# A change to a kernel

A Trainium2 kernel in raw Bass. Each change is traced through the code before it is run; then its result is given, and at the end why.

## The inputs

From the reference program:

~~~python
kernel_name = 'mk_adj_resnorm_d1_adj_r2_1f7e69'
_drawn_inputs = setup_inputs
def setup_inputs(seed: int=0):
    np.random.seed(seed)
    _w = jnp.asarray
    def _rec_inputs():
        import jax
        import jax.numpy as jnp
        _gk = jax.random.key(seed)
        x = -0.0001071 + 1.001 * jax.random.normal(jax.random.fold_in(_gk, 1), (8, 1500, 64), jnp.float32)
        _w = (1.0 + jnp.arange(1500, dtype=jnp.float32)) ** (-0.5)
        _w = _w / _w.mean()
        _pij = jnp.clip(0.0106667 * _w[:, None] * _w[None, :], 0.0, 1.0)
        _a = jax.random.uniform(jax.random.fold_in(_gk, 2), (8, 1500, 1500)) < _pij
        _af = _a.astype(jnp.float32)
        adj = _af
        return (x, adj)
    x, adj = _rec_inputs()
    def _L0_gnn_setup():
        import jax, jax.numpy as jnp
        import numpy as np
        B, N, F = (2, 1500, 64)
        H, OUT, ATT = (4, 16, 16)
        DENSITY = 0.01
        key = jax.random.key(seed)
        ks = jax.random.split(key, 6)
        h = jax.random.normal(ks[0], (B, N, F), dtype=jnp.float32)
        a = (jax.random.uniform(ks[1], (B, N, N)) < DENSITY).astype(jnp.float32)
        glorot = lambda k, shape: jax.random.uniform(k, shape, jnp.float32, -1.0, 1.0) * jnp.sqrt(6.0 / (shape[-2] + shape[-1]))
        kernel = glorot(ks[2], (H, F, OUT))
        attention_kernel = glorot(ks[3], (H, F, ATT))
        attention_kernel_2 = glorot(ks[4], (H, F, ATT))
        bias = jax.random.normal(ks[5], (1, 1, H, OUT), dtype=jnp.float32) * 0.01
        return {'h': h, 'a': a, 'kernel': kernel, 'attention_kernel': attention_kernel, 'attention_kernel_2': attention_kernel_2, 'bias': bias}
    _L0_gnn_all = _L0_gnn_setup()
    _L0_gnn_in = {k: v for k, v in _L0_gnn_all.items() if k in ('kernel', 'attention_kernel', 'attention_kernel_2', 'bias')}
    del _L0_gnn_all
    return {'x': x, 'adj': adj, 'L0_gnn_kernel': _L0_gnn_in['kernel'], 'L0_gnn_attention_kernel': _L0_gnn_in['attention_kernel'], 'L0_gnn_attention_kernel_2': _L0_gnn_in['attention_kernel_2'], 'L0_gnn_bias': _L0_gnn_in['bias']}
def setup_inputs(seed=0):
    import zlib
    import numpy as np
    out = dict(_drawn_inputs(seed))
    spreads = {}
    factors = {'L0_gnn_bias': 7.56}
    for name, (base, spread) in spreads.items():
        noise = np.random.default_rng([zlib.crc32(name.encode()), seed]).standard_normal(out[name].shape)
        drawn = base * np.exp(spread * noise) if base else spread * noise
        out[name] = jnp.asarray(drawn.astype(out[name].dtype))
    for name, factor in factors.items():
        out[name] = (out[name] * factor).astype(out[name].dtype)
    return out
~~~

## The kernel

This version passes the check below. Parts that the changes do not touch are left out, as marked.

~~~python
from contextlib import ExitStack
import concourse.bass as bass
from concourse import mybir
F32 = mybir.dt.float32
BF16 = mybir.dt.bfloat16
I16 = mybir.dt.int16
I32 = mybir.dt.int32
ALU = mybir.AluOpType
ACT = mybir.ActivationFunctionType
AX_X = mybir.AxisListType.X
P = 128
B, N, F, H, D = 8, 1500, 64, 4, 16
NT = 12
NPAD = NT * P
TAIL = N - (NT - 1) * P
SJ = 4
NS = NT // SJ
W = SJ * P
WIDTH = (W, W, N - 2 * W)
HF = H * D
OW = 32
STEP = 1
UNITS = H // STEP
SV = NT * UNITS
VB = NS * SV
GB = NS * NT
BUFS = 6 // STEP
PROBS = 4
BIG = 2.0 ** 100
GAIN = 4.0
LOW = 0.05
EPS = 1e-5
EDGE_BITS, NO_EDGE_BITS = 16512.0, -4992.0
FLOOR = 2.0 ** -40
SELF_PART = (0, 0, 1, 1, 0, 2)
OTHER_PART = (0, 1, 0, 1, 2, 0)
KR = D * len(SELF_PART)
SAFE = 60.0
ROOT_STEPS = 3
ROOT = 3 + 3 * ROOT_STEPS
NEWTON = NS + ROOT - 1
SPLITS = 6 * NS
MAXIMA = NT * H
PARTS = 7
CONSTS = 4
STACK_DMAS = 2 * len(SELF_PART)
TAIL_CUT = 80
EDGE_INCS = (16 * NS, 16 * NS, 16 * NS, 16 * (NS + 1))
TURNS = 16 * SJ
XT_ROUNDS = 2
PROJ_ROUNDS = XT_ROUNDS + NS
VALS_ROUNDS = PROJ_ROUNDS + 2
PREP_ROUNDS = VALS_ROUNDS + 2
ROUNDS = PREP_ROUNDS + NS
VALUES_LAG = 2
LIFT_LAG = 3
ORDER = (("s", 0), ("l", 0), ("s", 1), ("l", 1), ("s", 2), ("l", 2), ("s", 3), ("l", 3), ("v", 0))
PREP_AT = [36, 40, 74, 78, 82, 86, 90, 120, 124]
OUT_AT = 13
NUMER_AT = 4
FINISH_AT = (None, 16, 19, 22, 25, 28, 31, 34, 45)
ROOT_AT = 46
ROOT_EVERY = 4
_USES = [n for _, n in sorted([(v, n) for n, v in enumerate(PREP_AT)]
                              + [(SV * k + OUT_AT, -1 - k) for k in range(NS)])]
PREP_PLACE = [1 + _USES.index(k) for k in range(PREP_ROUNDS)]
OUT_PLACE = [1 + _USES.index(-1 - k) for k in range(NS)]
OUT_PLACE_LAST = [1, 2, 3]
def gat_layer(nc, x, adj, w_feat, w_self, w_other, bias, out):
    with ExitStack() as ctx:
        def sb(name, shape, dt):
            return ctx.enter_context(nc.sbuf_tensor(name, shape, dt))
        def sem(name):
            return ctx.enter_context(nc.semaphore(name))
        w_proj = sb("w_proj", [F, 2 * HF], F32)
        w_val = sb("w_val", [F, HF], F32)
        bias_rep = sb("bias_rep", [P, HF], F32)
        ident = sb("ident", [P, P], F32)
        head_sum = sb("head_sum", [P, OW], F32)
        x_sb = [sb(f"x_sb{p}", [P, NT, F], F32) for p in range(2)]
        xT = sb("xT", [F, NPAD], F32)
        proj = sb("proj", [P, NPAD], F32)
        rest = sb("rest", [P, NPAD], F32)
        parts = [sb(f"part{k}", [P, NPAD], BF16) for k in range(3)]
        self_st = [sb(f"self_st{p}", [KR + 3, H, NPAD], BF16) for p in range(2)]
        other_st = [sb(f"other_st{p}", [KR + 3, H, NPAD], BF16) for p in range(2)]
        vals = [sb(f"vals{p}", [P, NT, H, OW], F32) for p in range(2)]
        edges = [sb(f"edges{j}", [P, N], F32) for j in range(SJ)]
        mask = [sb(f"mask{j}", [P, NPAD], BF16) for j in range(SJ)]
# ... lines 90 to 108 left out
        parts_dram = nc.dram_tensor("parts_dram", (3, P, NPAD), BF16).ap()
        z = ctx.enter_context(nc.psum_tensor("z", [P, 6, 512], F32))
        numer = ctx.enter_context(nc.psum_tensor("numer", [P, 512], F32))
        misc = ctx.enter_context(nc.psum_tensor("misc", [P, 512], F32))
        weights_in = sem("weights_in")
        x_in = sem("x_in")
        edges_in = [sem(f"edges_in{j}") for j in range(SJ)]
        consts = sem("consts")
        misc_full = sem("misc_full")
        misc_free = sem("misc_free")
        splits = sem("splits")
        stacks_in = sem("stacks_in")
# ... lines 121 to 136 left out
        pads = sem("pads")
        x_pads = sem("x_pads")
        mask_pads = sem("mask_pads")
        ident_ready = sem("ident_ready")
        vals_init = sem("vals_init")
        parts_out = sem("parts_out")
# ... lines 143 to 151 left out
        shift_rows = sem("shift_rows")
        ones_rows = sem("ones_rows")
        stored = [sem(f"stored{p}") for p in range(2)]
        block = ctx.enter_context(nc.Block())
        def at(b, per, n):
            return b * per + n
        def use(b, n):
            return b * ROUNDS + (PREP_ROUNDS - 1 + n)
        def batches(batch):
            for b in range(B):
                batch(b, b % 2, first=b == 0, last=b == B - 1)
        @block.sync
        def _(sp):
            def load_x(b, buf):
                sp.dma_start(x_sb[buf][:, 0:NT - 1, :],
                             x[b, 0:(NT - 1) * P, :].rearrange("(j p) f -> p j f", p=P)).then_inc(x_in, 16)
                sp.dma_start(x_sb[buf][0:TAIL, NT - 1, :], x[b, (NT - 1) * P:N, :]).then_inc(x_in, 16)
            def load_edges(b, st, j):
                r0 = (st * SJ + j) * P
                if r0 + P <= N:
                    sp.dma_start(edges[j][:, :], adj[b, r0:r0 + P, :]).then_inc(edges_in[j], 16)
                else:
                    sp.dma_start(edges[j][0:TAIL_CUT, :], adj[b, r0:r0 + TAIL_CUT, :]).then_inc(edges_in[j], 16)
                    sp.dma_start(edges[j][TAIL_CUT:TAIL, :], adj[b, r0 + TAIL_CUT:N, :]).then_inc(edges_in[j], 16)
            def turn(par, st, j):
                rows = P if (st % NS * SJ + j + 1) * P <= N else 96
                sp.dma_start_transpose(maskT[(par + st) % 2][:, :, j * P:j * P + rows],
                                       mask[j][0:rows, :]).then_inc(mask_in, 16)
            def stack(buf, k, done, written):
                sp.wait_ge(splits, done + (NS, 4 * NS, 6 * NS)[k])
                sp.dma_start(parts_dram[k, :, :], parts[k][:, :]).then_inc(parts_out, 16)
                sp.wait_ge(parts_out, written + 16 * (k + 1))
                for g in range(len(SELF_PART)):
                    rows = slice(g * D, (g + 1) * D)
                    if SELF_PART[g] == k:
                        sp.dma_start(self_st[buf][rows, :, :],
                                     parts_dram[k, 0:HF, :].rearrange("(h d) n -> d h n", h=H)).then_inc(stacks_in, 16)
                    if OTHER_PART[g] == k:
                        sp.dma_start(other_st[buf][rows, :, :],
                                     parts_dram[k, HF:2 * HF, :].rearrange("(h d) n -> d h n", h=H)
                                     ).then_inc(stacks_in, 16)
            sp.sem_inc(stored[0], 32)
            sp.sem_inc(stored[1], 32)
            sp.wait_ge(x_pads, 2)
            load_x(0, 0)
            sp.dma_start(w_proj[:, 0:HF].rearrange("f (h d) -> f h d", h=H),
                         w_self.rearrange("h f d -> f h d")).then_inc(weights_in, 16)
            sp.dma_start(w_proj[:, HF:2 * HF].rearrange("f (h d) -> f h d", h=H),
                         w_other.rearrange("h f d -> f h d")).then_inc(weights_in, 16)
            sp.dma_start(w_val[:, :].rearrange("f (h d) -> f h d", h=H),
                         w_feat.rearrange("h f d -> f h d")).then_inc(weights_in, 16)
            sp.dma_start(bias_rep[:, :],
                         bias.rearrange("a b h d -> (a b) (h d)").broadcast_to([P, HF])).then_inc(weights_in, 16)
            for j in range(SJ):
                load_edges(0, 0, j)
            for k in range(3):
                stack(0, k, 0, 0)
            for j in range(SJ):
                sp.wait_ge(mask_made, j + 1)
                turn(0, 0, j)
                load_edges(0, 1, j)
            def large_scores(b, par):
                with sp.Fori(0, NT - 1) as t:
                    sp.wait_ge(big_read, at(b, MAXIMA, 2) + t * H)
                    sp.dma_start(rest[:, 0:N], adj[b, bass.ts(t, P), :]).then_inc(big_adj_in, 16)
                sp.wait_ge(big_read, at(b, MAXIMA, 2 + (NT - 1) * H))
                sp.dma_start(rest[0:TAIL, 0:N], adj[b, (NT - 1) * P:N, :]).then_inc(big_adj_in, 16)
                sp.wait_ge(big_parts, at(b, PARTS, PARTS))
                sp.wait_ge(shift_rows, b + 1)
                for k in range(3):
                    sp.dma_start(self_st[par][KR + k:KR + k + 1, :, :].rearrange("p h (j n) -> p (h j) n", n=P),
                                 max_part[k][:, :]).then_inc(shift_in, 16)
            def store(b, par):
                sp.wait_ge(normed, at(b, 1, 2))
                sp.dma_start(out[b, 0:(NT - 1) * P, :].rearrange("(j p) f -> p j f", p=P),
                             cent[par][:, 0:NT - 1, :]).then_inc(stored[par], 16)
                sp.dma_start(out[b, (NT - 1) * P:N, :], cent[par][0:TAIL, NT - 1, :]).then_inc(stored[par], 16)
            def batch(b, par, first=False, last=False):
                sp.wait_ge(safe_ready, at(b, 1, 1))
                small = sp.value_load(safe[par][0:1, 0:1], min_val=0, max_val=1)
                with sp.If(small == 0):
                    large_scores(b, par)
                with sp.Else():
                    sp.sem_inc(big_adj_in, 16 * NT)
                    sp.sem_inc(shift_in, 16 * 3)
                for st in range(NS):
                    if not (last and st == NS - 1):
                        for j in range(SJ):
                            if j == 0:
                                sp.wait_ge(masked, at(b, VB, st * SV))
                            sp.wait_ge(mask_made, at(b, NT, (st + 1) * SJ + j + 1))
                            turn(par, st + 1, j)
                            if st + 2 < NS:
                                load_edges(b, st + 2, j)
                            elif not last:
                                load_edges(b + 1, st + 2 - NS, j)
                    if st == 0 and not last:
                        sp.wait_ge(resid, at(b, NS, 1))
                        load_x(b + 1, 1 - par)
                    if st == 1 and not last:
                        for k in range(3):
                            stack(1 - par, k, at(b, SPLITS, SPLITS), at(b, 48, 48))
                if not first:
                    store(b - 1, 1 - par)
                if last:
                    store(b, par)
# ... lines 258 to 261 left out
        def _(pool):
            pool.sem_inc(normed, 1)
            pool.memset(ident[:, :], 0.0).then_inc(consts, 1)
            pool.wait_ge(consts, 1)
            pool.affine_select(out=ident[:, :], in_=ident[:, :], compare_op=ALU.not_equal, fill=1.0, base=0,
                               pattern=[[-1, P]], channel_multiplier=1).then_inc(ident_ready, 1)
            for j in range(SJ):
                pool.memset(mask[j][:, N:NPAD].bitcast(I16), NO_EDGE_BITS).then_inc(mask_pads, 1)
            def make_mask(b, st, j):
                i = st * SJ + j
                rows = P if (i % NT + 1) * P <= N else TAIL
                per = EDGE_INCS[j]
                pool.wait_ge(edges_in[j], at(b, per, per + 16 if st == NS else
                                             per if st == NS - 1 else 16 * (st + 1)))
                if i >= SJ:
                    pool.wait_ge(mask_in, at(b, NS * TURNS, st * TURNS))
                pool.tensor_scalar(mask[j][0:rows, 0:N].bitcast(I16), edges[j][0:rows, :],
                                   EDGE_BITS - NO_EDGE_BITS, NO_EDGE_BITS, ALU.mult, ALU.add).then_inc(mask_made, 1)
            pool.wait_ge(mask_pads, SJ)
            for j in range(SJ):
                make_mask(0, 0, j)
            pool.memset(head_sum[:, :], 1.0).then_inc(consts, 1)
            pool.wait_ge(consts, 2)
            pool.affine_select(out=head_sum[:, :], in_=head_sum[:, :], compare_op=ALU.is_ge, fill=0.0, base=0,
                               pattern=[[-D, OW]], channel_multiplier=1).then_inc(consts, 1)
            pool.wait_ge(consts, 3)
            pool.affine_select(out=head_sum[:, :], in_=head_sum[:, :], compare_op=ALU.is_ge, fill=0.0, base=D - 1,
                               pattern=[[D, OW]], channel_multiplier=-1).then_inc(consts, 1)
            pool.wait_ge(consts, CONSTS)
            for p in range(2):
                pool.memset(other_st[p][KR:KR + 3, :, :], 1.0).then_inc(ones_rows, 1)
                pool.wait_ge(ones_rows, p + 1)
            pool.memset(self_st[0][KR:KR + 3, :, :], 0.0).then_inc(shift_rows, 1)
            pool.wait_ge(shift_rows, 1)
            def split(k, n):
                cols = slice((k % NS) * W, (k % NS + 1) * W)
                step = k // NS
                if k >= NS:
                    pool.wait_ge(splits, n + k - NS + 1)
                if step in (0, 3, 5):
                    src, dst = ((proj, parts[0]), None, None, (rest, parts[1]), None, (rest, parts[2]))[step]
                    pool.tensor_scalar(dst[:, cols], src[:, cols], 1.0, 0.0, ALU.mult, ALU.add).then_inc(splits, 1)
                elif step == 1:
                    pool.tensor_tensor(rest[:, cols], proj[:, cols], parts[0][:, cols],
                                       ALU.subtract).then_inc(splits, 1)
                elif step == 4:
                    pool.tensor_tensor(rest[:, cols], rest[:, cols], parts[1][:, cols],
                                       ALU.subtract).then_inc(splits, 1)
                else:
                    pool.tensor_tensor(proj[:, cols], proj[:, cols], proj[:, cols], ALU.mult).then_inc(splits, 1)
            def center(b, par, st):
                buf = par if st >= 0 else 1 - par
                rows = cent[buf][:, st % NS * SJ:(st % NS + 1) * SJ, :]
                pool.wait_ge(mean_ready, at(b, NS, st + 1))
                if st == 0:
                    pool.wait_ge(stored[par], (b - par) * 16 + 32)
                pool.tensor_tensor(rows, yb[:, :, :], mean[:, :].unsqueeze(2).broadcast_to([P, SJ, HF]),
                                   ALU.subtract).then_inc(centered, 1)
                pool.wait_ge(centered, at(b, NS, st + 1))
                pool.tensor_tensor(sq[:, :, :], rows, rows, ALU.mult).then_inc(squared, 1)
            def scale_rows(b, par):
                pool.wait_ge(rstd_ready, at(b, 1, 1))
                pool.tensor_tensor(cent[par][:, :, :], cent[par][:, :, :],
                                   rstd[:, :].unsqueeze(2).broadcast_to([P, NT, HF]), ALU.mult).then_inc(normed, 1)
            def batch(b, par, first=False, last=False):
                for st in range(NS):
                    if not (last and st == NS - 1):
                        for j in range(SJ):
                            make_mask(b, st + 1, j)
                    if st == 0:
                        if not last:
                            pool.wait_ge(lifted, at(b, VB, 0))
                            pool.wait_ge(mask_made, at(b, NT, 2 * SJ))
                            pool.memset(self_st[1 - par][KR:KR + 3, :, :], 0.0).then_inc(shift_rows, 1)
                            pool.wait_ge(shift_rows, b + 2)
                        if not first:
                            center(b, par, -1)
                    elif st == 1:
                        if not last:
                            pool.wait_ge(parts_out, at(b, 48, 48))
                            for k in range(SPLITS):
                                if k < NS:
                                    pool.wait_ge(misc_free, use(b, PREP_PLACE[XT_ROUNDS + k]) + 1)
                                if k == 2 * NS:
                                    center(b, par, 0)
                                split(k, at(b, SPLITS, SPLITS))
                        else:
                            center(b, par, 0)
                    else:
                        if not first:
                            scale_rows(b - 1, 1 - par)
                        center(b, par, 1)
            batches(batch)
            center(B, 0, -1)
            scale_rows(B - 1, 1)
        @block.tensor
        def _(pe):
            def xT_round(buf, r, n):
                pe.wait_ge(misc_free, n)
                for k in range(3):
                    j = 6 * r + 2 * k
                    m = nc.tensor.transpose(misc[:, k * P:(k + 1) * P],
                                            x_sb[buf][:, j:j + 2, :].rearrange("p j f -> p (j f)"), ident[:, :])
                m.then_inc(misc_full, 1)
            def proj_round(r, n):
                pe.wait_ge(misc_free, n)
                nc.tensor.matmul(misc[:, 0:W], w_proj[:, :], xT[:, r * W:(r + 1) * W],
                                 start=True, stop=True).then_inc(misc_full, 1)
            def vals_round(r, n):
                pe.wait_ge(misc_free, n)
                for c in range(8 * r, min(8 * r + 8, NT)):
                    m = nc.tensor.matmul(misc[:, (c - 8 * r) * HF:(c - 8 * r + 1) * HF], xT[:, c * P:(c + 1) * P],
                                         w_val[:, :], start=True, stop=True)
                m.then_inc(misc_full, 1)
            def norms_round(r, n, split_done):
                pe.wait_ge(misc_free, n)
                if r == 0:
                    pe.wait_ge(splits, split_done - 3 * NS)
                    for k in range(NS):
                        m = nc.tensor.matmul(misc[k * OW:(k + 1) * OW, 0:W], head_sum[:, :],
                                             proj[:, k * W:(k + 1) * W], start=True, stop=True,
                                             skip_group_check=True)
                else:
                    m = nc.tensor.transpose(misc[:, 0:P], norm[:, :], ident[:, :])
                m.then_inc(misc_full, 1)
            def prep_round(buf, r, n, split_done):
                if r < XT_ROUNDS:
                    xT_round(buf, r, n)
                elif r < PROJ_ROUNDS:
                    proj_round(r - XT_ROUNDS, n)
                elif r < VALS_ROUNDS:
                    vals_round(r - PROJ_ROUNDS, n)
                else:
                    norms_round(r - VALS_ROUNDS, n, split_done)
            def out_round(n):
                pe.wait_ge(misc_free, n)
                for j in range(SJ):
                    m = nc.tensor.transpose(misc[:, j * P:(j + 1) * P], o_sb[:, j * P:(j + 1) * P], ident[:, :])
                m.then_inc(misc_full, 1)
            pe.wait_ge(ident_ready, 1)
            pe.wait_ge(x_in, 32)
            for r in range(PREP_ROUNDS):
                if r == XT_ROUNDS:
                    pe.wait_ge(weights_in, 64)
                if r == VALS_ROUNDS:
                    pe.wait_ge(consts, CONSTS)
                    pe.wait_ge(pads, 3)
                prep_round(0, r, r + 1, SPLITS)
            def scores(v, par, i, start):
                st, c, h = v // SV, v // UNITS % NT, v % UNITS * STEP + i
                rows = slice(0, KR if start else KR + 3)
                return nc.tensor.matmul(z[:, v % BUFS * STEP + i, 0:WIDTH[st]], other_st[par][rows, h, c * P:(c + 1) * P],
                                        self_st[par][rows, h, st * W:st * W + WIDTH[st]], start=start, stop=not start,
                                        skip_group_check=True)
            def score(v, b, par):
                pe.wait_ge(expd, at(b, VB, v + 1))
                for i in range(STEP):
                    m = scores(v, par, i, True)
                m.then_inc(scored, 1)
            def lift(v, b, par):
                pe.wait_ge(masked, at(b, VB, v + 1))
                for i in range(STEP):
                    m = scores(v, par, i, False)
                m.then_inc(lifted, 1)
# ... lines 426 to 444 left out
            def large_scores(b, par):
                pe.wait_ge(expd, at(b, VB, BUFS))
                with pe.Fori(0, NT) as t:
                    large_tile(b, par, t, t * H)
                pe.wait_ge(big_parts, at(b, PARTS, 3))
                nc.tensor.transpose(z[:, 0, 0:P], row_max[:, :], ident[:, :]).then_inc(big_turned, 1)
                pe.wait_ge(big_parts, at(b, PARTS, PARTS))
            def lift_before(v, b, par):
                if v >= LIFT_LAG:
                    lift(v - LIFT_LAG, b, par)
                elif b:
                    lift(VB + v - LIFT_LAG, b - 1, 1 - par)
            def batch(b, par, first=False, last=False):
                pe.wait_ge(stacks_in, at(b, 16 * STACK_DMAS, 16 * STACK_DMAS))
                pe.wait_ge(safe_ready, at(b, 1, 1))
                small = pe.value_load(safe[par][0:1, 0:1], min_val=0, max_val=1)
                with pe.If(small == 0):
                    for v in range(LIFT_LAG):
                        lift_before(v, b, par)
                    large_scores(b, par)
                    pe.wait_ge(shift_in, at(b, 16 * 3, 16 * 3))
                    for v in range(LIFT_LAG):
                        score(v, b, par)
                with pe.Else():
                    pe.sem_inc(big_scored, MAXIMA)
                    pe.sem_inc(big_turned, 1)
                    for v in range(LIFT_LAG):
                        score(v, b, par)
                        lift_before(v, b, par)
                pe.wait_ge(shift_rows, b + 1)
                pe.wait_ge(ones_rows, 2)
                for n in range(GB):
                    for op, i in ORDER:
                        v, g = n * UNITS + i, n - VALUES_LAG
                        if op == "s":
                            if v >= LIFT_LAG:
                                score(v, b, par)
                            if v in PREP_AT and not last:
                                r = PREP_AT.index(v)
                                if r == 0:
                                    pe.wait_ge(x_in, at(b, 32, 64))
                                prep_round(1 - par, r, use(b, PREP_PLACE[r]), at(b, SPLITS, 2 * SPLITS))
                            if v % SV == OUT_AT and not (first and v == OUT_AT):
                                k = v // SV
                                pe.wait_ge(numer_free, at(b, NS, k + 1))
                                out_round(use(b, (OUT_PLACE_LAST if last else OUT_PLACE)[k]))
                        elif op == "l":
                            if v >= LIFT_LAG:
                                lift_before(v, b, par)
                        elif g >= 0:
                            values(g, b, par)
                        elif not first:
                            values(GB + g, b - 1, 1 - par)
# ... lines 498 to 504 left out
        @block.scalar
        def _(act):
            act.sem_inc(expd, BUFS)
            act.sem_inc(misc_free, 1)
            act.sem_inc(numer_free, 1)
            def take(buf, r, n):
                act.wait_ge(misc_full, n)
                if r < XT_ROUNDS:
                    for k in range(2):
                        m = nc.scalar.copy(
                            xT[:, 6 * P * r:6 * P * (r + 1)].rearrange("f (j k n) -> f j k n", k=2, n=P)[:, :, k, :],
                            misc[k * F:(k + 1) * F, 0:3 * P].rearrange("f (j n) -> f j n", n=P))
                    m.then_inc(misc_free, 1)
                elif r < PROJ_ROUNDS:
                    s0 = (r - XT_ROUNDS) * W
                    nc.scalar.copy(proj[:, s0:s0 + W], misc[:, 0:W]).then_inc(misc_free, 1)
                else:
                    c0 = 8 * (r - PROJ_ROUNDS)
                    c1 = min(c0 + 8, NT)
                    nc.scalar.copy(vals[buf][:, c0:c1, :, 0:D],
                                   misc[:, 0:(c1 - c0) * HF].rearrange("p (c h d) -> p c h d", c=c1 - c0, h=H)
                                   ).then_inc(misc_free, 1)
            def numer_out(b, st):
                act.wait_ge(pv_done, at(b, GB, (st + 1) * NT + PROBS))
                nc.scalar.copy(o_sb[:, :], numer[:, 0:W]).then_inc(numer_free, 1)
            for r in range(VALS_ROUNDS):
                if r == PROJ_ROUNDS:
                    act.wait_ge(vals_init, 4)
                take(0, r, r + 1)
            def batch(b, par, first=False, last=False):
                for v in range(VB):
                    st, g = v // SV, v // UNITS
                    act.wait_ge(lifted, at(b, VB, v + 1))
                    if v % UNITS == 0:
                        act.wait_ge(pv_done, at(b, GB, g + 1))
                    nc.scalar.activation(probs[:, g % PROBS, v % UNITS * STEP:(v % UNITS + 1) * STEP, 0:WIDTH[st]],
                                         z[:, v % BUFS * STEP:(v % BUFS + 1) * STEP, 0:WIDTH[st]], ACT.Exp, scale=LOW
                                         ).then_inc(expd, 1)
                    if v % SV == NUMER_AT and not (first and st == 0):
                        numer_out(b, st - 1)
                    if v + LIFT_LAG in PREP_AT[:VALS_ROUNDS] and not last:
                        n = PREP_AT.index(v + LIFT_LAG)
                        take(1 - par, n, use(b, PREP_PLACE[n]))
            batches(batch)
            numer_out(B, -1)
        @block.vector
        def _(dve):
# ... lines 552 to 556 left out
            for p in range(2):
                dve.memset(vals[p][:, :, :, :], 0.0).then_inc(vals_init, 1)
                dve.wait_ge(vals_init, 2 * p + 1)
                dve.memset(vals[p][:, :, :, D:D + 1], 1.0).then_inc(vals_init, 1)
            for m in (norm, row_max, row_tmp):
                dve.memset(m[:, :], 0.0).then_inc(pads, 1)
            def split(k):
                cols = slice((k % NS) * W, (k % NS + 1) * W)
                step = k // NS
                if k >= NS:
                    dve.wait_ge(splits, k - NS + 1)
                if step in (0, 3, 5):
                    src, dst = ((proj, parts[0]), None, None, (rest, parts[1]), None, (rest, parts[2]))[step]
                    if step == 0:
                        dve.wait_ge(misc_free, XT_ROUNDS + k + 2)
                    nc.vector.tensor_copy(dst[:, cols], src[:, cols]).then_inc(splits, 1)
                elif step == 1:
                    nc.vector.tensor_tensor(rest[:, cols], proj[:, cols], parts[0][:, cols],
                                            ALU.subtract).then_inc(splits, 1)
                elif step == 4:
                    nc.vector.tensor_tensor(rest[:, cols], rest[:, cols], parts[1][:, cols],
                                            ALU.subtract).then_inc(splits, 1)
                else:
                    nc.vector.tensor_tensor(proj[:, cols], proj[:, cols], proj[:, cols], ALU.mult).then_inc(splits, 1)
            def norms(buf, r, n, flags):
                dve.wait_ge(misc_full, n)
                if r == 0:
                    nc.vector.reduce_max(norm[0:NS * OW, 0:1], misc[0:NS * OW, 0:W], axis=AX_X).then_inc(misc_free, 1)
                else:
                    nc.vector.reduce_max(flag_f[0:1, 0:2 * H],
                                         misc[0:1, 0:NS * OW].rearrange("p (k c) -> p c k", c=OW)[:, 0:2 * H, :],
                                         axis=AX_X).then_inc(misc_free, 1)
                    dve.wait_ge(misc_free, n + 1)
                    nc.vector.reduce_max(flag_f[0:1, 2 * H:2 * H + 2],
                                         flag_f[0:1, 0:2 * H].rearrange("p (k h) -> p k h", h=H),
                                         axis=AX_X).then_inc(flag, 1)
                    dve.wait_ge(flag, flags + 1)
                    nc.vector.tensor_tensor(flag_f[0:1, 2 * H + 2:2 * H + 3], flag_f[0:1, 2 * H:2 * H + 1],
                                            flag_f[0:1, 2 * H + 1:2 * H + 2], ALU.mult).then_inc(flag, 1)
                    dve.wait_ge(flag, flags + 2)
                    nc.vector.tensor_scalar(flag_f[0:1, 2 * H + 3:2 * H + 4], flag_f[0:1, 2 * H + 2:2 * H + 3],
                                            1.0 / 16, SAFE * SAFE, ALU.mult, ALU.is_le).then_inc(flag, 1)
                    dve.wait_ge(flag, flags + 3)
                    nc.vector.tensor_copy(safe[buf][0:1, 0:1], flag_f[0:1, 2 * H + 3:2 * H + 4]).then_inc(safe_ready, 1)
# ... lines 601 to 681 left out
            def inverse_root(step, b):
# ... lines 683 to 693 left out
                elif step % 3 == 0:
                    nc.vector.tensor_tensor(t, y, y, ALU.mult).then_inc(newton, 1)
                elif step % 3 == 1:
                    nc.vector.scalar_tensor_tensor(t, t, -0.5, v, ALU.mult, ALU.mult).then_inc(newton, 1)
                else:
                    nc.vector.scalar_tensor_tensor(y, t, 1.5, y, ALU.add, ALU.mult
                                                   ).then_inc(rstd_ready if step == ROOT - 1 else newton, 1)
            for k in range(SPLITS):
                split(k)
            for r in range(2):
                norms(0, r, VALS_ROUNDS + r + 1, 0)
            def batch(b, par, first=False, last=False):
                dve.wait_ge(safe_ready, at(b, 1, 1))
                small = dve.value_load(safe[par][0:1, 0:1], min_val=0, max_val=1)
                with dve.If(small == 0):
                    large_scores(b)
                with dve.Else():
                    dve.sem_inc(big_read, MAXIMA)
                    dve.sem_inc(big_max, MAXIMA + NT)
                    dve.sem_inc(big_parts, PARTS)
                for v in range(VB):
                    relu_mask(v, b, par)
                    if v - LIFT_LAG in PREP_AT[VALS_ROUNDS:] and not last:
                        n = PREP_AT.index(v - LIFT_LAG)
                        norms(1 - par, n - VALS_ROUNDS, use(b, PREP_PLACE[n]), at(b, 3, 3))
                    k = v // SV
                    if v % SV in FINISH_AT and not (first and k == 0):
                        finish(FINISH_AT.index(v % SV), k - 1, b, par,
                               use(b, (OUT_PLACE_LAST if last else OUT_PLACE)[k]))
                    if v - ROOT_AT in range(0, ROOT_EVERY * ROOT, ROOT_EVERY) and not first:
                        inverse_root((v - ROOT_AT) // ROOT_EVERY, b - 1)
# ... lines 725 to 729 left out
_INS = ["x", "adj", "L0_gnn_kernel", "L0_gnn_attention_kernel", "L0_gnn_attention_kernel_2", "L0_gnn_bias"]
def kernel(**inputs):
# ... lines 732 to 737 left out
    for name in _INS:
        a = _np.ascontiguousarray(inputs[name])
        arrays[f"in_{name}"] = a
        args.append(nc.dram_tensor(f"in_{name}", a.shape, _mybir.dt.from_np(a.dtype), kind="ExternalInput").ap())
    out = nc.dram_tensor("out", (B, N, F), F32, kind="ExternalOutput").ap()
# ... lines 743 to 746 left out
~~~

## The check

Each version is built for the chip and then run in the instruction-level simulator with its race detector on. The run must end, and the outputs must be finite and agree with the reference within bounds. A version can fail by a data race, a semaphore race, a deadlock, NaN or inf, wrong values, a read of memory that it has not written, or a refusal by the build. The simulator fills memory that was never written with NaN and refuses most reads of bytes that still belong to an earlier tile.

## Change 1, to the kernel above

~~~diff
--- before.py
+++ after.py
@@ -1,3 +1,4 @@
+import struct
 from contextlib import ExitStack
 import concourse.bass as bass
 from concourse import mybir
@@ -32,6 +33,7 @@
 EPS = 1e-5
 EDGE_BITS, NO_EDGE_BITS = 16512.0, -4992.0
 FLOOR = 2.0 ** -40
+ONES = struct.unpack("f", struct.pack("I", 0x3F803F80))[0]
 SELF_PART = (0, 0, 1, 1, 0, 2)
 OTHER_PART = (0, 1, 0, 1, 2, 0)
 KR = D * len(SELF_PART)
@@ -39,6 +41,7 @@
 ROOT_STEPS = 3
 ROOT = 3 + 3 * ROOT_STEPS
 NEWTON = NS + ROOT - 1
+WARM_UP = 12
 SPLITS = 6 * NS
 MAXIMA = NT * H
 PARTS = 7
@@ -111,6 +114,12 @@
         numer = ctx.enter_context(nc.psum_tensor("numer", [P, 512], F32))
         misc = ctx.enter_context(nc.psum_tensor("misc", [P, 512], F32))
         weights_in = sem("weights_in")
+        bias_in = sem("bias_in")
+        first_full = sem("first_full")
+        first_taken = sem("first_taken")
+        first_rest = sem("first_rest")
+        first_squares = sem("first_squares")
+        first_part = [sem(f"first_part{k}") for k in range(3)]
         x_in = sem("x_in")
         edges_in = [sem(f"edges_in{j}") for j in range(SJ)]
         consts = sem("consts")
@@ -194,21 +203,13 @@
             sp.sem_inc(stored[1], 32)
             sp.wait_ge(x_pads, 2)
             load_x(0, 0)
-            sp.dma_start(w_proj[:, 0:HF].rearrange("f (h d) -> f h d", h=H),
-                         w_self.rearrange("h f d -> f h d")).then_inc(weights_in, 16)
-            sp.dma_start(w_proj[:, HF:2 * HF].rearrange("f (h d) -> f h d", h=H),
-                         w_other.rearrange("h f d -> f h d")).then_inc(weights_in, 16)
-            sp.dma_start(w_val[:, :].rearrange("f (h d) -> f h d", h=H),
-                         w_feat.rearrange("h f d -> f h d")).then_inc(weights_in, 16)
-            sp.dma_start(bias_rep[:, :],
-                         bias.rearrange("a b h d -> (a b) (h d)").broadcast_to([P, HF])).then_inc(weights_in, 16)
             for j in range(SJ):
                 load_edges(0, 0, j)
-            for k in range(3):
-                stack(0, k, 0, 0)
             for j in range(SJ):
                 sp.wait_ge(mask_made, j + 1)
                 turn(0, 0, j)
+            sp.wait_ge(stacks_in, 16 * STACK_DMAS)
+            for j in range(SJ):
                 load_edges(0, 1, j)
             def large_scores(b, par):
                 with sp.Fori(0, NT - 1) as t:
@@ -265,8 +266,6 @@
             pool.wait_ge(consts, 1)
             pool.affine_select(out=ident[:, :], in_=ident[:, :], compare_op=ALU.not_equal, fill=1.0, base=0,
                                pattern=[[-1, P]], channel_multiplier=1).then_inc(ident_ready, 1)
-            for j in range(SJ):
-                pool.memset(mask[j][:, N:NPAD].bitcast(I16), NO_EDGE_BITS).then_inc(mask_pads, 1)
             def make_mask(b, st, j):
                 i = st * SJ + j
                 rows = P if (i % NT + 1) * P <= N else TAIL
@@ -277,9 +276,11 @@
                     pool.wait_ge(mask_in, at(b, NS * TURNS, st * TURNS))
                 pool.tensor_scalar(mask[j][0:rows, 0:N].bitcast(I16), edges[j][0:rows, :],
                                    EDGE_BITS - NO_EDGE_BITS, NO_EDGE_BITS, ALU.mult, ALU.add).then_inc(mask_made, 1)
-            pool.wait_ge(mask_pads, SJ)
-            for j in range(SJ):
-                make_mask(0, 0, j)
+            pool.wait_ge(ident_ready, 1)
+            pool.memset(other_st[0][KR:KR + 3, :, :].bitcast(F32), ONES).then_inc(ones_rows, 1)
+            pool.wait_ge(ones_rows, 1)
+            pool.memset(self_st[0][KR:KR + 3, :, :].bitcast(F32), 0.0).then_inc(shift_rows, 1)
+            pool.wait_ge(shift_rows, 1)
             pool.memset(head_sum[:, :], 1.0).then_inc(consts, 1)
             pool.wait_ge(consts, 2)
             pool.affine_select(out=head_sum[:, :], in_=head_sum[:, :], compare_op=ALU.is_ge, fill=0.0, base=0,
@@ -287,12 +288,11 @@
             pool.wait_ge(consts, 3)
             pool.affine_select(out=head_sum[:, :], in_=head_sum[:, :], compare_op=ALU.is_ge, fill=0.0, base=D - 1,
                                pattern=[[D, OW]], channel_multiplier=-1).then_inc(consts, 1)
-            pool.wait_ge(consts, CONSTS)
-            for p in range(2):
-                pool.memset(other_st[p][KR:KR + 3, :, :], 1.0).then_inc(ones_rows, 1)
-                pool.wait_ge(ones_rows, p + 1)
-            pool.memset(self_st[0][KR:KR + 3, :, :], 0.0).then_inc(shift_rows, 1)
-            pool.wait_ge(shift_rows, 1)
+            for j in range(SJ):
+                pool.memset(mask[j][:, N:NPAD].bitcast(I16), NO_EDGE_BITS).then_inc(mask_pads, 1)
+            pool.wait_ge(mask_pads, SJ)
+            for j in range(SJ):
+                make_mask(0, 0, j)
             def split(k, n):
                 cols = slice((k % NS) * W, (k % NS + 1) * W)
                 step = k // NS
@@ -332,8 +332,11 @@
                         if not last:
                             pool.wait_ge(lifted, at(b, VB, 0))
                             pool.wait_ge(mask_made, at(b, NT, 2 * SJ))
-                            pool.memset(self_st[1 - par][KR:KR + 3, :, :], 0.0).then_inc(shift_rows, 1)
+                            pool.memset(self_st[1 - par][KR:KR + 3, :, :].bitcast(F32), 0.0).then_inc(shift_rows, 1)
                             pool.wait_ge(shift_rows, b + 2)
+                            if first:
+                                pool.memset(other_st[1][KR:KR + 3, :, :].bitcast(F32), ONES).then_inc(ones_rows, 1)
+                                pool.wait_ge(ones_rows, 2)
                         if not first:
                             center(b, par, -1)
                     elif st == 1:
@@ -356,27 +359,27 @@
             scale_rows(B - 1, 1)
         @block.tensor
         def _(pe):
-            def xT_round(buf, r, n):
-                pe.wait_ge(misc_free, n)
+            def turn_x(dst, buf, r):
                 for k in range(3):
                     j = 6 * r + 2 * k
-                    m = nc.tensor.transpose(misc[:, k * P:(k + 1) * P],
+                    m = nc.tensor.transpose(dst[:, k * P:(k + 1) * P],
                                             x_sb[buf][:, j:j + 2, :].rearrange("p j f -> p (j f)"), ident[:, :])
-                m.then_inc(misc_full, 1)
-            def proj_round(r, n):
-                pe.wait_ge(misc_free, n)
-                nc.tensor.matmul(misc[:, 0:W], w_proj[:, :], xT[:, r * W:(r + 1) * W],
-                                 start=True, stop=True).then_inc(misc_full, 1)
-            def vals_round(r, n):
-                pe.wait_ge(misc_free, n)
+                return m
+            def project(dst, r):
+                return nc.tensor.matmul(dst[:, 0:W], w_proj[:, :], xT[:, r * W:(r + 1) * W], start=True, stop=True,
+                                        skip_group_check=True)
+            def value_rows(dst, r):
                 for c in range(8 * r, min(8 * r + 8, NT)):
-                    m = nc.tensor.matmul(misc[:, (c - 8 * r) * HF:(c - 8 * r + 1) * HF], xT[:, c * P:(c + 1) * P],
-                                         w_val[:, :], start=True, stop=True)
-                m.then_inc(misc_full, 1)
+                    m = nc.tensor.matmul(dst[:, (c - 8 * r) * HF:(c - 8 * r + 1) * HF], xT[:, c * P:(c + 1) * P],
+                                         w_val[:, :], start=True, stop=True, skip_group_check=True)
+                return m
             def norms_round(r, n, split_done):
                 pe.wait_ge(misc_free, n)
                 if r == 0:
-                    pe.wait_ge(splits, split_done - 3 * NS)
+                    if split_done:
+                        pe.wait_ge(splits, split_done - 3 * NS)
+                    else:
+                        pe.wait_ge(first_squares, NS)
                     for k in range(NS):
                         m = nc.tensor.matmul(misc[k * OW:(k + 1) * OW, 0:W], head_sum[:, :],
                                              proj[:, k * W:(k + 1) * W], start=True, stop=True,
@@ -385,28 +388,40 @@
                     m = nc.tensor.transpose(misc[:, 0:P], norm[:, :], ident[:, :])
                 m.then_inc(misc_full, 1)
             def prep_round(buf, r, n, split_done):
+                if r >= VALS_ROUNDS:
+                    norms_round(r - VALS_ROUNDS, n, split_done)
+                    return
+                pe.wait_ge(misc_free, n)
                 if r < XT_ROUNDS:
-                    xT_round(buf, r, n)
+                    m = turn_x(misc, buf, r)
                 elif r < PROJ_ROUNDS:
-                    proj_round(r - XT_ROUNDS, n)
-                elif r < VALS_ROUNDS:
-                    vals_round(r - PROJ_ROUNDS, n)
+                    m = project(misc, r - XT_ROUNDS)
                 else:
-                    norms_round(r - VALS_ROUNDS, n, split_done)
+                    m = value_rows(misc, r - PROJ_ROUNDS)
+                m.then_inc(misc_full, 1)
             def out_round(n):
                 pe.wait_ge(misc_free, n)
                 for j in range(SJ):
                     m = nc.tensor.transpose(misc[:, j * P:(j + 1) * P], o_sb[:, j * P:(j + 1) * P], ident[:, :])
                 m.then_inc(misc_full, 1)
+            pe.sem_inc(misc_full, VALS_ROUNDS)
             pe.wait_ge(ident_ready, 1)
+            for k in range(WARM_UP):
+                nc.tensor.transpose(misc[:, 0:P], ident[:, :], ident[:, :])
             pe.wait_ge(x_in, 32)
-            for r in range(PREP_ROUNDS):
-                if r == XT_ROUNDS:
-                    pe.wait_ge(weights_in, 64)
-                if r == VALS_ROUNDS:
-                    pe.wait_ge(consts, CONSTS)
-                    pe.wait_ge(pads, 3)
-                prep_round(0, r, r + 1, SPLITS)
+            for r in range(XT_ROUNDS):
+                turn_x(z[:, r, :], 0, r).then_inc(first_full, 1)
+            pe.wait_ge(weights_in, 48)
+            for r in range(NS):
+                pe.wait_ge(first_taken, min(r + 1, XT_ROUNDS))
+                project(z[:, 2 + r, :], r).then_inc(first_full, 1)
+            for r in range(2):
+                value_rows(z[:, (5, 0)[r], :], r).then_inc(first_full, 1)
+            pe.wait_ge(consts, CONSTS)
+            pe.wait_ge(pads, 3)
+            for r in range(2):
+                norms_round(r, VALS_ROUNDS + r + 1, 0)
+            pe.wait_ge(first_taken, XT_ROUNDS + 2)
             def scores(v, par, i, start):
                 st, c, h = v // SV, v // UNITS % NT, v % UNITS * STEP + i
                 rows = slice(0, KR if start else KR + 3)
@@ -472,7 +487,7 @@
                         score(v, b, par)
                         lift_before(v, b, par)
                 pe.wait_ge(shift_rows, b + 1)
-                pe.wait_ge(ones_rows, 2)
+                pe.wait_ge(ones_rows, 1 if first else 2)
                 for n in range(GB):
                     for op, i in ORDER:
                         v, g = n * UNITS + i, n - VALUES_LAG
@@ -505,32 +520,70 @@
         @block.scalar
         def _(act):
             act.sem_inc(expd, BUFS)
-            act.sem_inc(misc_free, 1)
+            act.sem_inc(misc_free, 1 + VALS_ROUNDS)
             act.sem_inc(numer_free, 1)
+            act.dma_start(w_proj[:, 0:HF].rearrange("f (h d) -> f h d", h=H),
+                          w_self.rearrange("h f d -> f h d")).then_inc(weights_in, 16)
+            act.dma_start(w_proj[:, HF:2 * HF].rearrange("f (h d) -> f h d", h=H),
+                          w_other.rearrange("h f d -> f h d")).then_inc(weights_in, 16)
+            act.dma_start(w_val[:, :].rearrange("f (h d) -> f h d", h=H),
+                          w_feat.rearrange("h f d -> f h d")).then_inc(weights_in, 16)
+            act.dma_start(bias_rep[:, :],
+                          bias.rearrange("a b h d -> (a b) (h d)").broadcast_to([P, HF])).then_inc(bias_in, 16)
+            def take_xT(src, r):
+                for k in range(2):
+                    m = nc.scalar.copy(
+                        xT[:, 6 * P * r:6 * P * (r + 1)].rearrange("f (j k n) -> f j k n", k=2, n=P)[:, :, k, :],
+                        src[k * F:(k + 1) * F, 0:3 * P].rearrange("f (j n) -> f j n", n=P))
+                return m
+            def take_values(src, buf, r):
+                c0, c1 = 8 * r, min(8 * r + 8, NT)
+                return nc.scalar.copy(vals[buf][:, c0:c1, :, 0:D],
+                                      src[:, 0:(c1 - c0) * HF].rearrange("p (c h d) -> p c h d", c=c1 - c0, h=H))
             def take(buf, r, n):
                 act.wait_ge(misc_full, n)
                 if r < XT_ROUNDS:
-                    for k in range(2):
-                        m = nc.scalar.copy(
-                            xT[:, 6 * P * r:6 * P * (r + 1)].rearrange("f (j k n) -> f j k n", k=2, n=P)[:, :, k, :],
-                            misc[k * F:(k + 1) * F, 0:3 * P].rearrange("f (j n) -> f j n", n=P))
-                    m.then_inc(misc_free, 1)
+                    m = take_xT(misc, r)
                 elif r < PROJ_ROUNDS:
                     s0 = (r - XT_ROUNDS) * W
-                    nc.scalar.copy(proj[:, s0:s0 + W], misc[:, 0:W]).then_inc(misc_free, 1)
+                    m = nc.scalar.copy(proj[:, s0:s0 + W], misc[:, 0:W])
                 else:
-                    c0 = 8 * (r - PROJ_ROUNDS)
-                    c1 = min(c0 + 8, NT)
-                    nc.scalar.copy(vals[buf][:, c0:c1, :, 0:D],
-                                   misc[:, 0:(c1 - c0) * HF].rearrange("p (c h d) -> p c h d", c=c1 - c0, h=H)
-                                   ).then_inc(misc_free, 1)
+                    m = take_values(misc, buf, r - PROJ_ROUNDS)
+                m.then_inc(misc_free, 1)
             def numer_out(b, st):
                 act.wait_ge(pv_done, at(b, GB, (st + 1) * NT + PROBS))
                 nc.scalar.copy(o_sb[:, :], numer[:, 0:W]).then_inc(numer_free, 1)
-            for r in range(VALS_ROUNDS):
-                if r == PROJ_ROUNDS:
-                    act.wait_ge(vals_init, 4)
-                take(0, r, r + 1)
+            def first_stack(k):
+                act.wait_ge(parts_out, 16 * (k + 1))
+                for g in range(len(SELF_PART)):
+                    rows = slice(g * D, (g + 1) * D)
+                    if SELF_PART[g] == k:
+                        act.dma_start(self_st[0][rows, :, :],
+                                      parts_dram[k, 0:HF, :].rearrange("(h d) n -> d h n", h=H)).then_inc(stacks_in, 16)
+                    if OTHER_PART[g] == k:
+                        act.dma_start(other_st[0][rows, :, :],
+                                      parts_dram[k, HF:2 * HF, :].rearrange("(h d) n -> d h n", h=H)
+                                      ).then_inc(stacks_in, 16)
+            for r in range(XT_ROUNDS):
+                act.wait_ge(first_full, r + 1)
+                take_xT(z[:, r, :], r).then_inc(first_taken, 1)
+            for r in range(NS):
+                act.wait_ge(first_full, XT_ROUNDS + r + 1)
+                nc.scalar.copy(parts[0][:, r * W:(r + 1) * W], z[:, 2 + r, 0:W]).then_inc(first_part[0], 1)
+            act.wait_ge(first_part[0], NS)
+            act.dma_start(parts_dram[0, :, :], parts[0][:, :]).then_inc(parts_out, 16)
+            for r in range(NS):
+                act.wait_ge(first_rest, r + 1)
+                nc.scalar.activation(proj[:, r * W:(r + 1) * W], z[:, 2 + r, 0:W], ACT.Square).then_inc(first_squares, 1)
+            act.wait_ge(vals_init, 4)
+            for r in range(2):
+                act.wait_ge(first_full, PROJ_ROUNDS + r + 1)
+                take_values(z[:, (5, 0)[r], :], 0, r).then_inc(first_taken, 1)
+            first_stack(0)
+            for k in (1, 2):
+                act.wait_ge(first_part[k], NS)
+                act.dma_start(parts_dram[k, :, :], parts[k][:, :]).then_inc(parts_out, 16)
+                first_stack(k)
             def batch(b, par, first=False, last=False):
                 for v in range(VB):
                     st, g = v // SV, v // UNITS
@@ -560,24 +613,6 @@
                 dve.memset(vals[p][:, :, :, D:D + 1], 1.0).then_inc(vals_init, 1)
             for m in (norm, row_max, row_tmp):
                 dve.memset(m[:, :], 0.0).then_inc(pads, 1)
-            def split(k):
-                cols = slice((k % NS) * W, (k % NS + 1) * W)
-                step = k // NS
-                if k >= NS:
-                    dve.wait_ge(splits, k - NS + 1)
-                if step in (0, 3, 5):
-                    src, dst = ((proj, parts[0]), None, None, (rest, parts[1]), None, (rest, parts[2]))[step]
-                    if step == 0:
-                        dve.wait_ge(misc_free, XT_ROUNDS + k + 2)
-                    nc.vector.tensor_copy(dst[:, cols], src[:, cols]).then_inc(splits, 1)
-                elif step == 1:
-                    nc.vector.tensor_tensor(rest[:, cols], proj[:, cols], parts[0][:, cols],
-                                            ALU.subtract).then_inc(splits, 1)
-                elif step == 4:
-                    nc.vector.tensor_tensor(rest[:, cols], rest[:, cols], parts[1][:, cols],
-                                            ALU.subtract).then_inc(splits, 1)
-                else:
-                    nc.vector.tensor_tensor(proj[:, cols], proj[:, cols], proj[:, cols], ALU.mult).then_inc(splits, 1)
             def norms(buf, r, n, flags):
                 dve.wait_ge(misc_full, n)
                 if r == 0:
@@ -698,10 +733,25 @@
                 else:
                     nc.vector.scalar_tensor_tensor(y, t, 1.5, y, ALU.add, ALU.mult
                                                    ).then_inc(rstd_ready if step == ROOT - 1 else newton, 1)
-            for k in range(SPLITS):
-                split(k)
+            for r in range(NS):
+                cols = slice(r * W, (r + 1) * W)
+                dve.wait_ge(first_part[0], r + 1)
+                nc.vector.tensor_tensor(rest[:, cols], z[:, 2 + r, 0:W], parts[0][:, cols],
+                                        ALU.subtract).then_inc(first_rest, 1)
+            for r in range(NS):
+                cols = slice(r * W, (r + 1) * W)
+                dve.wait_ge(first_rest, r + 1)
+                nc.vector.tensor_copy(parts[1][:, cols], rest[:, cols]).then_inc(first_part[1], 1)
+            for r in range(NS):
+                cols = slice(r * W, (r + 1) * W)
+                dve.wait_ge(first_part[1], r + 1)
+                nc.vector.tensor_tensor(parts[2][:, cols], rest[:, cols], parts[1][:, cols],
+                                        ALU.subtract).then_inc(first_part[2], 1)
+            dve.wait_ge(first_part[2], NS)
+            dve.sem_inc(splits, SPLITS)
             for r in range(2):
                 norms(0, r, VALS_ROUNDS + r + 1, 0)
+            dve.wait_ge(bias_in, 16)
             def batch(b, par, first=False, last=False):
                 dve.wait_ge(safe_ready, at(b, 1, 1))
                 small = dve.value_load(safe[par][0:1, 0:1], min_val=0, max_val=1)
~~~

### Trace

1. Hunks in order.
 - `ONES`: a float with bits 0x3F803F80. `WARM_UP = 12`.
 - Eight new semaphores: `bias_in`, `first_full`, `first_taken`, `first_rest`, `first_squares`, `first_part[0..2]`.
 - SP: drops the weight loads and `stack(0, k, 0, 0)`; waits `stacks_in` 192 before `load_edges(0, 1, j)`.
 - Pool: mask pads and `make_mask(0,0,j)` moved behind the constants; the row 96..98 memsets are float32 views; `other_st[1]` is filled in batch 0.
 - PE: helpers take a destination; the first preparation goes into `z` banks 0..5; `misc_full` is raised by 7; warm-up transposes go to `misc`.
 - ACT: weight and bias loads, first copies, squares, part DMAs, `first_stack`; `misc_free` starts at 8.
 - DVE: old `split` gone; three new loops, `sem_inc(splits, 18)`, wait on `bias_in`.

2. Are the counts of `misc` intact? XT_ROUNDS=2, PROJ_ROUNDS=5, VALS_ROUNDS=7, PREP_ROUNDS=9. `norms_round(0, 8, 0)` waits `misc_free` 8, given by `sem_inc(misc_free, 1 + VALS_ROUNDS)`. `misc_full` goes 7 to 8, and DVE waits 8 in `norms(0, 0, 8, 0)`. Its `reduce_max` makes `misc_free` 9, which PE waits for in round 1. `misc_full` becomes 9, DVE makes `misc_free` 10 and waits `n + 1` = 10. In batch 0 the out round at v=13 is skipped and the next place is 2, so `use(0, 2)` = 10. The totals equal the old ones, and each increment hangs causally on the wait before it. No waiter asks for 1..7 any more.

3. Warm-up: twelve transposes write `misc[:, 0:P]` with no wait on `misc_free`. Who else touches that bank then? ACT and DVE first read `misc` at `misc_full` 8, raised by a later PE matmul. The Trainium skill's TensorE page has MATMULs start and complete in program order. `ident` is behind `ident_ready`. No conflict.

4. First PE part in `z`. Rounds 0 and 1 write banks 0 and 1; ACT waits `first_full` 1 and 2, so `first_taken` is 1 and 2. `project` r=0 reads xT 0..511, inside the 768 columns of the first take, and waits 1; r=1 reads 512..1023 and waits 2; r=2 waits 2. Banks 2, 3, 4 are written. `value_rows` r=0 writes bank 5 (8 x 64 = 512 columns); r=1 writes bank 0 (256 columns). Is bank 0 still being read? `first_taken` 2 was waited in r=1, behind both xT copies. Weights: three DMAs give 48, the awaited number.

5. Do ACT and DVE meet in one bank of 2..4? ACT copies bank 2+r, raising `first_part[0]` to r+1; DVE then reads bank 2+r after waiting r+1. ACT returns with Square only after `first_rest` r+1. At r=1, DVE reads bank 3 while ACT may copy bank 4 or square bank 2, which differ. PE meanwhile writes only 5 and 0. No collision is reachable.

6. Is `z` free when `score` starts? `expd` starts at 6, so it protects nothing. PE waits `first_squares` 3 inside `norms_round`, which lies behind all DVE reads (`first_rest` 3) and ACT reads of banks 2..4. `wait_ge(first_taken, 4)` covers banks 5 and 0, and also the write of `vals[0]` that the removed `misc_free` chain once covered. Scores use `start=True`, so old bits are cleared.

7. Values of the split. `parts[0]` is the bfloat16 of z; `rest` = z - parts[0], one PSUM input only, legal on DVE; `parts[1]` copies `rest`; `parts[2]` = rest - parts[1] rounded on output, the same number as before. DVE waits before each read: `first_rest` r+1, `first_part[1]` r+1. `proj` gets z squared, which is what `head_sum` must sum; nobody in the first phase needs unsquared `proj`. PE waits `first_squares` 3 before reading it.

8. DRAM and stacks. DMA of part 0 follows `first_part[0]` 3; `first_stack(0)` waits `parts_out` 16; parts 1 and 2 wait their own 3 and then 32 and 48. Per k the stack DMAs number 6, 4, 2 (SELF_PART: three 0s, two 1s, one 2; OTHER_PART the same), total 12, so `stacks_in` = 192. Could SP's batch 1 `stack` overwrite `parts_dram` while ACT's DMAs read it? SP has waited `stacks_in` 192 before its batches. The two issuers of `parts_out` and `stacks_in` are therefore ordered, and each wait asks for the full total.

9. `splits`: DVE adds 18 after `first_part[2]` 3. Could a Pool increment come first and satisfy a wait wrongly? Pool's `split` waits a batch 0 `misc_free` value, which needs PE past `safe_ready`, raised by DVE after the `sem_inc`. PE's later wait is 36 - 9 = 27, unchanged. Pool's overwrite of `parts` waits `parts_out` 48, behind DVE's reads of `rest` and `parts[1]`.

10. Pool reorder. The `consts` values: ident memset 1, head_sum memset 2, selects 3 and 4. The wait for 4 is dropped; `head_sum`'s reader PE waits `CONSTS`. Mask pads are awaited (4) before the first mask and its transpose. The edge wait 32 for `make_mask(0,1,j)` depends on SP, which depends on stacks from ACT; ACT depends on PE, DVE, `x_in` and early Pool constants, none on masks. No cycle: SP's four turns wait `mask_made` 1..4, which Pool gives from edges already loaded.

11. Ones rows. Each 1536-element bfloat16 row becomes 768 float32 words; half-words 0x3F80 are 1.0. Rows 96..98 are disjoint from stack rows 0..95. PE in batch 0 waits 1 and reads `other_st[0]`. Batch 1 first runs `lift_before` for batch 0, still buffer 0, and waits 2 before its own lifts. Pool raises 2 in batch 0 at st=0 with nothing of PE's batch 1 needed. The order holds.

12. Bias: the old wait of 64 covered `bias_rep`; now DVE waits `bias_in` 16 before its batches. The use in `finish` is not printed, nor is `values`; no printed line of another engine reads it. ACT may issue DMAs (HWDGE). SP's transposes run beside plain ACT DMAs, and the Trainium skill's DMA page says a transpose next to ordinary DMAs needs nothing; only one transposing stream exists.

13. Weighing: no fault was found. The riskiest new access is the first `score` writing `z` banks that ACT and DVE have just read; `pe.wait_ge(first_squares, NS)` and `pe.wait_ge(first_taken, XT_ROUNDS + 2)` close it. A small residue lies in unseen lines and the float32 view. The forecast is a pass.

Verdict before the run: it passes the check (chance of passing: 88 in 100).

### Result

The version passed the check. It also gave the right result on a Trainium2 chip.

## Why change 1 passed

A near version failed with a data race:

~~~text
PsumBankConflict: PSUM bank conflict (core 0): Activation READ(z) and the earlier DVE READ(z) both use PSUM bank 2, partitions 0-31, and nothing orders them: the earlier instruction is DVE instruction #10 and engine Activation is only synchronized with DVE instructions through #2.
Prior Instruction I-11714 : DVE TensorTensor wait:S[first_part0]>=1 out=[dt.float32@rest_set:[[1536, 128], [1, 512]]] in=[dt.float32@z_set+1024:[[3072, 128], [1, 512]], dt.bfloat16@part0_set:[[1536, 128], [1, 512]]] op=AluOpType.subtract  update:S[first_rest]++1
[cut]
~~~

From that version to this one:

~~~diff
--- before.py
+++ after.py
@@ -574,4 +574,5 @@
             act.dma_start(parts_dram[0, :, :], parts[0][:, :]).then_inc(parts_out, 16)
             for r in range(NS):
+                act.wait_ge(first_rest, r + 1)
                 nc.scalar.activation(proj[:, r * W:(r + 1) * W], z[:, 2 + r, 0:W], ACT.Square).then_inc(first_squares, 1)
             act.wait_ge(vals_init, 4)
~~~

The riskiest place is the first preparation in `z`. ACT's Square and DVE's subtract both read bank `2 + r`, and two reads still collide: the Trainium skill's PSUM page lists a ScalarE read with a VectorE read on one bank and quadrant among the measured collisions. ACT's own copy of the bank is ordered before DVE by `dve.wait_ge(first_part[0], r + 1)`. The return to the bank is ordered by `act.wait_ge(first_rest, r + 1)`, which DVE raises on its subtract.

The near version lacks only that wait. Its message names the pair: Activation READ(z) against the DVE TensorTensor that waits `first_part0>=1`, reads `z_set+1024` and raises `first_rest`, in PSUM bank 2. `act.wait_ge(first_part[0], NS)` orders ACT only behind its own copies, never behind DVE.

The same wait serves PE. `pe.wait_ge(first_squares, NS)` stands for ACT's reads, and it also stands for DVE's reads only because each square follows its `first_rest`. PE has that order a second time, since its waits for `misc_free` 9 and `safe_ready` 1 need DVE increments that come after the subtracts. `pe.wait_ge(first_taken, XT_ROUNDS + 2)` then frees banks 5 and 0 before `score` writes `z`. That is needed because the initial `expd` count of 6 lets the first six scores through.

The trace in hindsight. The forecast was right. Step 5 decided it, and step 6 carried the order on to PE.

Step 3: "ACT and DVE first read `misc` at `misc_full` 8" holds for DVE only. ACT's first `take` waits `use(0, 2)` = 10.

Step 5: "PE meanwhile writes only 5 and 0" is false. While DVE reads bank 3, `project` may still write bank 4; this is a different bank, so the conclusion stands.

Step 11: "Each 1536-element bfloat16 row" is one head's stretch. A partition row of the view holds 4 x 1536 = 6144 elements, or 3072 float32 words.

Step 12 rested on left-out lines for the use of `bias_rep`. The pass settles that doubt, and the float32 view, for the simulator; the correct chip run agrees.

To carry over. When a change makes two engines read the same PSUM bank in turns, check that an engine returning to the bank waits for the other engine's read of it, not just for its own earlier reads.
